# Selective state-space (Mamba-2 style) block followed by a quantised feed-forward layer

A Trainium2 kernel in raw Bass, and a series of changes to it. Each change is traced through the code, then its result is given.

The main part walks eight batches in 16 slots each, one slot per pair of heads, and every engine runs each stage of a slot at a fixed lag (`LAG_SSD` = 4, `LAG_M` = 5, `LAG_STATE` = 6, `LAG_Y` = 7). For each slot SP loads three rows into one of four places of `spread`: two decay rows and one row of running products. Vector scans the decay rows into `lm` and copies the chunk-end products into `pend`, GpSimd multiplies the product row into `cdec`, and TensorE forms the slot's y from these and the chunk states in `hpk`. Engines are ordered only by counting semaphores, and `after` turns a batch and an index into the count to wait for. A feed-forward stage then works on the block's output.

## The inputs

The reference program's inputs, by name, type and shape:

~~~text
L0_attn_hidden_states: float32 [8, 512, 128]
L0_attn_norm_w: float32 [128]
L0_attn_in_proj_w: float32 [128, 5152]
L0_attn_conv_w: float32 [3072, 4]
L0_attn_conv_b: float32 [3072]
L0_attn_dt_bias: float32 [32]
L0_attn_A_log: float32 [32]
L0_attn_D: float32 [32]
L0_attn_gate_norm_w: float32 [2048]
L0_attn_out_proj_w: float32 [2048, 128]
L0_ffn_ln1_g: float32 [128]
L0_ffn_ln1_b: float32 [128]
L0_ffn_w1: float32 [512, 128]
L0_ffn_b1: float32 [512]
L0_ffn_ln2_g: float32 [512]
L0_ffn_ln2_b: float32 [512]
L0_ffn_w2: float32 [128, 512]
L0_ffn_b2: float32 [128]
~~~

## The kernel

This version passes the check below. Parts that the changes do not touch are left out, as marked.

~~~python
from contextlib import ExitStack
import numpy as np
import concourse.bass as bass
from concourse import mybir
F32 = mybir.dt.float32
F32R = mybir.dt.float32r
BF16 = mybir.dt.bfloat16
ALU = mybir.AluOpType
ACT = mybir.ActivationFunctionType
AX_X = mybir.AxisListType.X
P = 128
NB, S, DM = 8, 512, 128
H, HP, G, NS, KW = 32, 64, 8, 64, 4
DI = H * HP
CH = S // P
NCH = NB * CH
UNITS, R = G // 2, 4
SLOTS = UNITS * R
TILES = 10
CONVS = 6
HID = 512
HT = HID // P
EPS = 1e-5
MAGIC = 1.5 * 2.0 ** 23
Z0, X0, B0, C0, DT0 = 0, DI, 2 * DI, 2 * DI + G * NS, 2 * DI + 2 * G * NS
DPROJ = DT0 + H
PLAN = [[2], [3, 4], [0, 1], [5]]
CONV_ORDER = [(q, t) for q in range(UNITS) for r in range(R) for t in PLAN[r]]
NCONV = len(CONV_ORDER)
def tap_numbers():
    found, n = {}, 0
    for q in range(UNITS):
        for r in range(R):
            for shift in range(1, KW):
                for t in PLAN[r]:
                    found[q, t, shift] = n
                    n += 1
    return found
TAP = tap_numbers()
NTAP = len(TAP)
LAG_SSD, LAG_M, LAG_STATE, LAG_Y, LAG_SUM, LAG_VAR, LAG_FACTOR, LAG_NORM, LAG_OUT = 4, 5, 6, 7, 8, 12, 13, 14, 15
NXW = 2 * (CH - 1)
SUM_SLOTS, QUANT_SLOTS, QUANT_END = (5, 6), (6, 7), 12
EARLY_STEPS = {12: -2, 13: -1, 14: 0}
XN_SLOT = 7
XO_SLOT = LAG_OUT
def back(b, n, lag):
    m = n - lag
    while m < 0:
        b, m = b - 1, m + SLOTS
    if isinstance(b, int) and not 0 <= b < NB:
        return None
    return b, m
def following(b):
    return None if isinstance(b, int) and b + 1 >= NB else b + 1
def misc_plan():
    plan = []
    for q in range(UNITS):
        for r in range(R):
            n = 4 * q + r
            plan.append((n, "xt", LAG_SSD, 0))
            plan.append((n, "s", LAG_STATE, 0))
            if r == 0:
                plan.append((n, "var", LAG_VAR, 0))
                plan += [(n, "cb", LAG_SSD, 0), (n, "cb", LAG_SSD, 1)]
            if r == 1:
                plan.append((n, "bt", LAG_M, 0))
# ... lines 68 to 73 left out
MISC = misc_plan()
DT_STEPS = 16
ROOT_STEPS = (2, 10)
EARLY_ROWS = {1: (1, 2), 2: (3, 4), 3: (5, 6, 7)}
PROJ = [(4 * q + r, t) for q in range(UNITS) for r in range(R) for t in PLAN[r] + ["z"]]
assert len(PROJ) % 2 == 0
FIRST_BANKS = (0, 4, 1, 5, 6, 7)
assert len(MISC) % 2 == 0
def log1p_series(degree=9):
    fit = np.polynomial.chebyshev.Chebyshev.interpolate(lambda x: np.log1p(0.5 + 0.5 * x) / (0.5 + 0.5 * x), degree)
    return [float(c) * 2.0 ** k for k, c in enumerate(np.polynomial.chebyshev.cheb2poly(fit.coef))]
def build(nc, hid_in, norm_w, in_w, conv_w, conv_b, dt_bias, a_log, d_skip, gnorm_w, out_w,
          ln1_g, ln1_b, w1, b1, ln2_g, ln2_b, w2, b2, out):
    ctx = ExitStack()
    with ctx:
        def sb(name, shape, dt=F32):
            return ctx.enter_context(nc.sbuf_tensor(name, shape, dt))
        def pb(name, shape, dt=F32):
            return ctx.enter_context(nc.psum_tensor(name, shape, dt))
        def sem(name):
            return ctx.enter_context(nc.semaphore(name))
# ... lines 95 to 116 left out
        dt_all = sb("dt_all", [P, NCH, H])
        spread = sb("spread", [P, R, 3, S])
        da_dram = nc.dram_tensor("decay_scratch", (H, NB * S), F32, kind="Internal").ap()
        pr_dram = nc.dram_tensor("product_scratch", (H, NB * S), F32, kind="Internal").ap()
        xn_dram = nc.dram_tensor("xn_scratch", (P, NCH, DM), F32, kind="Internal").ap()
        res_dram = nc.dram_tensor("residual_scratch", (P, NCH, DM), F32, kind="Internal").ap()
        x1_dram = nc.dram_tensor("x1_scratch", (P, NCH, DM), F32, kind="Internal").ap()
# ... lines 124 to 134 left out
        cdec = sb("cdec", [P, 4, S])
        pend = sb("pend", [P, 4, CH])
        xw = sb("xw", [P, 2, CH - 1, P])
        hpk = sb("hpk", [P, 2, CH - 1, NS])
# ... lines 139 to 146 left out
        def xn_of(ring, b):
            return ring[:, bass.ds(b % 2, 1), :].rearrange("p a s -> p (a s)")
        def chan_of(q, t):
            return 0 if t == 0 else 1 + (CONVS - 1) * (q % 2) + t - 1
        bank = [pb(f"bank{i}", [P, S]) for i in range(8)]
        proj_bank, ident_bank, misc_bank, y_bank, out_bank = bank[0:2], bank[3], bank[4:6], (bank[6], bank[2]), bank[7]
        def tile_bank(b, n, t):
            if isinstance(b, int) and b == 0 and n < R and t != "z":
                return bank[FIRST_BANKS[CONV_ORDER.index((0, t))]]
            return proj_bank[PROJ.index((n, t)) % 2]
# ... lines 157 to 205 left out
        rows_stored = [sem("rows_stored_even"), sem("rows_stored_odd")]
        spread_loaded = [sem(f"spread_loaded_{i}") for i in range(R)]
        wo_scaled = sem("wo_scaled")
        proj_ready = sem("proj_ready")
# ... lines 210 to 229 left out
        scanned = sem("scanned")
        cdec_done = sem("cdec_done")
        pend_done = sem("pend_done")
        m_done = sem("m_done")
        s_ready = sem("s_ready")
        hstep = sem("hstep")
        y_ready = sem("y_ready")
        skipped = sem("skipped")
        gated_done = sem("gated_done")
# ... lines 239 to 283 left out
        def after(eng, s, per, b, i):
            if isinstance(b, int) and b * per + i + 1 <= 0:
                return
            eng.wait_ge(s, b * per + (i + 1))
        def xdt_there(eng, b, m):
            after(eng, xdt_done, 2 * CH * SLOTS, b, 2 * CH * (m + 1) - 1)
        def raw_t(i):
            return work[:, 1024 * i:1024 * i + 1024].rearrange("p (c d) -> p c d", d=DM)
# ... lines 292 to 311 left out
        def ffn_steps(step, loop):
            step(1, 1, 0)
            with loop(1, NB // 2 - 1) as k:
                step(k * 2, 0, k)
                step(k * 2 + 1, 1, k)
            for i in range(NB - 2, NB + 2):
                step(i, i % 2, i // 2)
        def early(step, b, n):
            if b == NB and n in EARLY_STEPS:
                i = EARLY_STEPS[n]
                step(i, i % 2, i // 2)
        def there(i, shift):
            return not isinstance(i, int) or 0 <= i + shift < NB
        def reach(eng, s, value, per, more=0):
            if isinstance(value, int) and value * per + more <= 0:
                return
            eng.wait_ge(s, value * per + more)
        def tile_sources(q):
            found = []
            bsrc = raw_w2[:, P * q:P * q + P]
            csrc = raw_w2[:, G * NS + P * q:G * NS + P * q + P]
            found.append((0, (bsrc, lambda w: w[:, q, 0, :])))
            found.append((1, (csrc, lambda w: w[:, q, 1, :])))
            for t0, at in ((2, X0), (CONVS, Z0)):
                src = raw_w[:, at + 512 * q:at + 512 * q + 512].rearrange("p (a r d) -> p r a d", a=2, r=R)
                found.append((t0, (src, lambda w, t0=t0: w[:, q, t0:t0 + R, :].rearrange("p r (a d) -> p r a d", a=2))))
            return found
        NSMALL = 2 + 2 * UNITS * 4 + 4 + 4
        def misc_position(kind, n, k=0):
            return [j for j, x in enumerate(MISC) if x[0] == n and x[1] == kind][k]
        def misc_of(kind, n, k=0):
            return misc_bank[misc_position(kind, n, k) % 2][:, :]
        block = ctx.enter_context(nc.Block())
        @block.sync
        def _(sp):
# ... lines 347 to 353 left out
            with nc.allow_non_contiguous_dma(reason="small parameters"):
                sp.dma_start(dtb[:, :], dt_bias.rearrange("(o h) -> o h", o=1).broadcast_to([P, H])).then_inc(small_loaded, 16)
                sp.dma_start(alog[:, :], a_log.rearrange("(o h) -> o h", o=1).broadcast_to([P, H])).then_inc(small_loaded, 16)
                for a in range(2):
                    half = slice(HP * a, HP * a + HP)
                    for q in range(UNITS):
                        sp.dma_start(cw[half, q, 2:CONVS, :],
                                     conv_w[0:DI].rearrange("(q a r p) k -> q a p r k", q=UNITS, a=2, r=R)[q, a]).then_inc(small_loaded, 16)
                        sp.dma_start(cb_bias[half, q, 2:CONVS],
                                     conv_b[0:DI].rearrange("(q a r p) -> q a p r", q=UNITS, a=2, r=R)[q, a]).then_inc(small_loaded, 16)
                        sp.dma_start(gnw[half, R * q:R * q + R],
                                     gnorm_w.rearrange("(q a r p) -> q a p r", q=UNITS, a=2, r=R)[q, a]).then_inc(small_loaded, 16)
                        sp.dma_start(dskip[half, R * q:R * q + R],
                                     d_skip.rearrange("(q a r) -> q a r", q=UNITS, a=2)[q, a:a + 1].broadcast_to([HP, R])).then_inc(small_loaded, 16)
                for t, at in ((0, DI), (1, DI + G * NS)):
                    sp.dma_start(cw[:, :, t, :], conv_w[at:at + G * NS].rearrange("(q p) k -> p q k", p=P)).then_inc(small_loaded, 16)
                    sp.dma_start(cb_bias[:, :, t], conv_b[at:at + G * NS].rearrange("(q p) -> p q", p=P)).then_inc(small_loaded, 16)
                sp.dma_start(fg1[:, :], ln1_g.rearrange("(p o) -> p o", o=1)).then_inc(small_loaded, 16)
                sp.dma_start(fb1[:, :], ln1_b.rearrange("(p o) -> p o", o=1)).then_inc(small_loaded, 16)
                sp.dma_start(fg2[:, :], ln2_g.rearrange("(t p) -> p t", p=P)).then_inc(small_loaded, 16)
                sp.dma_start(fb2[:, :], ln2_b.rearrange("(t p) -> p t", p=P)).then_inc(small_loaded, 16)
            for a in range(2):
                src = out_w.rearrange("(q a r p) d -> a p q r d", q=UNITS, a=2, r=R)[a]
                for q in range(UNITS):
                    sp.dma_start(w_out[HP * a:HP * a + HP, R * q:R * q + R, :], src[:, q]).then_inc(wo_loaded, 16)
            for i in range(4):
                sp.wait_ge(xn_done, i + 1)
                sp.dma_start(xn_dram[:, 8 * i:8 * i + 8, :], raw_t(i)).then_inc(xn_stored, 16)
            for i in range(4):
                sp.wait_ge(resid, i + 1)
                sp.dma_start(res_dram[:, 8 * i:8 * i + 8, :], xg[i]).then_inc(res_stored, 16)
            sp.wait_ge(res_stored, 64)
            sp.wait_ge(xn_stored, 64)
            def store_rows(i):
                sp.wait_ge(rows_ready, i + 1)
                sp.dma_start(da_dram[:, S * i:S * i + S], da_stage[i % 2]).then_inc(rows_stored[i % 2], 16)
                sp.dma_start(pr_dram[:, S * i:S * i + S], pr_stage[i % 2]).then_inc(rows_stored[i % 2], 16)
            def spread_rows(b, m):
                q, r = divmod(m, R)
                tok = bass.ds(b * S, S)
                after(sp, cdec_done, SLOTS, b, m - R)
                after(sp, pend_done, SLOTS, b, m - R)
                head = 8 * q + r
                sp.dma_start(spread[:, r, 0:2, :], da_dram[head:head + 5:4, tok].unsqueeze(0).broadcast_to([P, 2, S])).then_inc(spread_loaded[r], 16)
                for a in range(2):
                    sp.dma_start(spread[HP * a:HP * a + HP, r, 2, :],
                                 pr_dram[head + 4 * a:head + 4 * a + 1, tok].broadcast_to([HP, S])).then_inc(spread_loaded[r], 16)
            def residual_turn(b):
                if not (isinstance(b, int) and b < 2):
                    sp.wait_ge(x1_done, b - 1)
                    sp.dma_start(x1_dram[:, bass.ds((b - 2) * CH, CH), :], r_stage[:, :, :]).then_inc(x1_stored, 16)
                    sp.wait_ge(x1_stored, (b - 1) * 16)
                sp.dma_start(r_stage[:, :, :], res_dram[:, bass.ds((b - 1) * CH, CH), :]).then_inc(res_loaded, 16)
            def slot(b, n):
                if n == 0 and following(b) is not None:
                    sp.wait_ge(xnt_ready, b + 1)
                    sp.dma_start(xn_stage[:, :, :], xn_dram[:, bass.ds((b + 1) * CH, CH), :]).then_inc(staged, 16)
                if n == 2 and not (isinstance(b, int) and b == 0):
                    residual_turn(b)
                spread_rows(b, n)
            store_rows(0)
            sp.wait_ge(rows_stored[0], 32)
            for n in range(R):
                slot(0, n)
            for i in range(1, NB):
                store_rows(i)
            for k in range(2):
                sp.wait_ge(rows_stored[k], 32 * NB // 2)
            for n in range(R, SLOTS):
                slot(0, n)
            for n in range(SLOTS):
                slot(1, n)
            with sp.Fori(2, NB - 1) as b:
                for n in range(SLOTS):
                    slot(b, n)
            for n in range(SLOTS):
                slot(NB - 1, n)
            residual_turn(NB)
            sp.wait_ge(silu_done, NB * NCONV)
            sp.dma_start(qw[:, 0, :].rearrange("p (t d) -> p t d", d=DM), w1.rearrange("(t p) d -> p t d", p=P)).then_inc(q_load, 16)
            sp.dma_start(qw[:, 1, :], w2).then_inc(q_load, 16)
            def load(i, par):
                reach(sp, f_xn, i, CH, CH)
                sp.dma_start(fx[:, par, :, :], x1_dram[:, bass.ds((i + 2) * CH, CH), :]).then_inc(f_loaded[par], 16)
            def step(i, par, k):
                if there(i, 2) and not (isinstance(i, int) and i <= 1):
                    load(i, par)
            sp.wait_ge(m_done, NB * SLOTS)
            sp.wait_ge(y_ready, NB * SLOTS)
            for i in range(-2, 0):
                load(i, i % 2)
# ... lines 445 to 455 left out
        def _(gp):
# ... lines 457 to 478 left out
            def slot(b, n):
# ... lines 480 to 487 left out
                if back(b, n, LAG_NORM) is not None:
# ... lines 489 to 492 left out
                    gp.tensor_tensor(gated[:, v % 2, m % R, :], gated[:, v % 2, m % R, :], rbs[:, :], ALU.mult).then_inc(normed, 1)
                if back(b, n, LAG_SSD) is not None:
                    bb, m = back(b, n, LAG_SSD)
                    if m % R == 0:
                        after(gp, silu_done, NCONV, bb, CONV_ORDER.index((m // R, 1)))
                    after(gp, spread_loaded[m % R], 48 * UNITS, bb, 48 * (m // R) + 47)
                    after(gp, y_ready, SLOTS, bb, m - R)
                    gp.tensor_tensor(cdec[:, m % R, :], spread[:, m % R, 2, :], chan[:, chan_of(m // R, 1), :], ALU.mult).then_inc(cdec_done, 1)
                ssd = back(b, n, LAG_M)
                if ssd is not None:
                    bb, m = ssd
                    mq, mr = divmod(m, R)
                    after(gp, cb_copied, 2 * UNITS, bb, 2 * mq + 1)
# ... lines 506 to 518 left out
            def step(i, par, k):
# ... lines 520 to 531 left out
                if there(i, -1):
                    if isinstance(i, int) and i == 1:
                        gp.wait_ge(b_load, 32)
                    rest = fres[:, bass.ds((i - 1) * CH, CH), :]
                    gp.tensor_tensor(rest, rest, bias2[:, :].unsqueeze(1).broadcast_to([P, CH, DM]), ALU.add).then_inc(f_xb, 1)
            for n in range(SLOTS):
                slot(0, n)
# ... lines 539 to 548 left out
        def _(act):
# ... lines 550 to 555 left out
            for b in range(NB):
                if b == 1:
                    act.wait_ge(w2_loaded, 32)
                    act.activation(raw_w2, raw_w2, ACT.Copy, scale=nw[:, :]).then_inc(w_norm, 1)
                act.wait_ge(xn_t, b + 1)
                if b >= 2:
                    act.wait_ge(dt_mm, b - 1)
                act.activation(xn_cm[b % 2][:, :], bank[b % 2][:, :], ACT.Copy).then_inc(xn_copied, 1)
            act.wait_ge(xnt_ready, 1)
            act.activation(xn_hi[:, 0, :], bank[6][:, :], ACT.Copy).then_inc(hi_done, 1)
            act.wait_ge(dt_raw, 2)
            act.activation(wk[1], wk[0], ACT.Abs).then_inc(raw_parts, 1)
            act.wait_ge(raw_parts, 1)
            act.activation(wk[1], wk[1], ACT.Exp, scale=-1.0).then_inc(dtstep_a, 1)
            act.wait_ge(dt_aux, 2)
            act.activation(aexp[:, :, :], aexp[:, :, :], ACT.Exp).then_inc(dtstep_a, 1)
            act.wait_ge(w_loaded, 16)
            act.activation(raw_w, raw_w, ACT.Copy, scale=nw[:, :]).then_inc(w_norm, 1)
            act.wait_ge(w_norm, 2)
            for q in range(UNITS):
                for t0, src in tile_sources(q):
                    act.activation(src[1](w_hi), src[0], ACT.Copy).then_inc(whi, 1)
            act.wait_ge(wo_loaded, 16 * 2 * UNITS)
            act.wait_ge(small_loaded, NSMALL * 16)
            for k in range(SLOTS):
                act.activation(w_out[:, k, :], w_out[:, k, :], ACT.Copy, scale=gnw[:, k:k + 1]).then_inc(wo_scaled, 1)
            act.wait_ge(dtstep_v, DT_STEPS)
            act.activation(wk[4], wk[4], ACT.Exp, scale=-1.0).then_inc(dtstep_a, 1)
            act.wait_ge(dtstep_a, 3)
            act.wait_ge(xn_stored, 64)
            def rows(i):
                act.wait_ge(da_t, i + 1)
                if i >= 2:
                    act.wait_ge(rows_stored[i % 2], 32 * (i // 2))
                act.activation(da_stage[i % 2], bank[2][0:H, :], ACT.Copy).then_inc(da_copied, 1)
            rows(0)
            act.wait_ge(res_stored, 64)
            def slot(b, n):
                q, r = divmod(n, R)
                real = not (isinstance(b, int) and b == NB)
                weigh = back(b, n, LAG_M)
                if weigh is not None:
                    bb, m = weigh
                    mr = m % R
                    after(act, scanned, 2 * SLOTS, bb, 2 * m + 1)
                    xdt_there(act, bb, m)
                    after(act, s_ready, SLOTS, bb, m - 2)
                    for c in range(CH - 1):
                        for a in range(2):
                            half = slice(HP * a, HP * a + HP)
                            act.activation(xw[:, mr % 2, c, half], xdt[:, mr, P * c + HP * a:P * c + HP * a + HP], ACT.Copy,
                                           scale=lm[:, mr, a, P * c + P - 1:P * c + P]).then_inc(xw_done, 1)
                if real:
                    for t in PLAN[r]:
                        ci = CONV_ORDER.index((q, t))
                        after(act, proj_ready, NCONV, b, ci)
                        after(act, silu_done, NCONV, b, ci - 4)
                        act.activation(conv[:, ci % 4, :], tile_bank(b, n, t)[:, :], ACT.Identity,
                                       scale=cw[:, q, t, KW - 1:KW], bias=cb_bias[:, q, t:t + 1]).then_inc(acc_init, 1)
                prev = back(b, n, 1)
                if prev is not None:
                    bb, m = prev
                    pq, prr = divmod(m, R)
                    for t in PLAN[prr]:
                        i = CONV_ORDER.index((pq, t))
                        after(act, tap, NTAP, bb, TAP[pq, t, KW - 1])
                        if t == 0:
                            after(act, bt_ready, UNITS, bb, pq - 1)
                            after(act, cb_ready, 2 * UNITS, bb, 2 * (pq - 1) + 1)
                        elif t == 1:
                            after(act, cdec_done, SLOTS, bb, 4 * (pq - 2) + 3)
                        else:
                            after(act, skipped, SLOTS, bb, 4 * (pq - 2) + t - 2)
                        act.activation(chan[:, chan_of(pq, t), :], conv[:, i % 4, :], ACT.Silu).then_inc(silu_done, 1)
                ssd = back(b, n, LAG_SSD)
                if isinstance(b, int) and (b, n) == (0, LAG_SUM):
                    for k in range(2):
                        act.wait_ge(rows_stored[k], 32 * NB // 2)
                if ssd is not None:
                    bb, m = ssd
                    after(act, xt_ready, SLOTS, bb, m)
                    after(act, y_ready, SLOTS, bb, m - 4)
                    for c in range(CH):
                        for a in range(2):
                            at = P * c + HP * a
                            head = 8 * (m // R) + 4 * a + r
                            dt_h = dt_all[:, bass.ds(bb * CH + c, 1), head:head + 1].rearrange("p c h -> p (c h)")
                            act.activation(xdt[:, r, at:at + HP], misc_of("xt", n)[:, at:at + HP], ACT.Copy, scale=dt_h).then_inc(xdt_done, 1)
                yy = back(b, n, LAG_SUM)
                if yy is not None:
# ... lines 646 to 656 left out
                if r == 1 and back(b, n, LAG_FACTOR) is not None:
# ... lines 658 to 660 left out
                    after(act, rbc_ready, UNITS, bb, v - 1)
                    act.activation(rexp[:, :, :], rtok[:, :].unsqueeze(2).broadcast_to([P, 2 * CH, HP]), ACT.Copy).then_inc(rexp_done, 1)
                if n == XN_SLOT and following(b) is not None:
                    after(act, xnt_ready, 1, b, 1)
                    act.activation(xn_of(xn_hi, following(b)), misc_of("xn", n), ACT.Copy).then_inc(hi_done, 1)
                if n == XO_SLOT - 1 and back(b, n, SLOTS) is not None:
                    bb, _ = back(b, n, SLOTS)
                    after(act, out_step, SLOTS, bb, SLOTS - 1)
                    after(act, xo_ready, 1, bb, -1)
                    act.activation(ocm[:, :], out_bank[:, :], ACT.Copy).then_inc(out_copied, 1)
                if r == 0 and back(b, n, LAG_VAR) is not None:
                    bb, m = back(b, n, LAG_VAR)
# ... lines 673 to 677 left out
                if r == 1 and back(b, n, LAG_M) is not None:
# ... lines 679 to 681 left out
                    after(act, s_ready, SLOTS, bb, m - 1)
                    act.activation(bt[:, :, :], misc_of("bt", n).rearrange("p (c d) -> p c d", c=CH), ACT.Copy).then_inc(bt_copied, 1)
                if ssd is not None:
                    bb, m = ssd
                    after(act, z_ready, SLOTS, bb, m)
                    after(act, gated_done, SLOTS, bb, m - 4)
                    act.activation(gate[:, m % R, :], tile_bank(b, n, "z")[:, :], ACT.Silu).then_inc(gate_done, 1)
                if r == 0 and ssd is not None:
                    bb, m = ssd
                    v = m // R
                    for a in range(2):
                        after(act, cb_ready, 2 * UNITS, bb, 2 * v + a)
                        after(act, m_done, SLOTS, bb, m - 1)
                        act.activation(cbs[:, a, :], misc_of("cb", n, a), ACT.Copy).then_inc(cb_copied, 1)
                if r == 1 and back(b, n, LAG_FACTOR) is not None:
                    bb, m = back(b, n, LAG_FACTOR)
                    v = m // R
                    after(act, rbc_ready, UNITS, bb, v)
                    after(act, normed, SLOTS, bb, 4 * v - 1)
                    act.activation(rbs[:, :], misc_of("rbc", n), ACT.Copy).then_inc(rbc_copied, 1)
            def step(i, par, k):
                if there(i, 0):
# ... lines 704 to 728 left out
            for b in (NB - 1, NB):
                for n in range(SLOTS):
# ... lines 731 to 735 left out
                    if (b, n) == (NB, QUANT_END):
                        for k in range(2):
                            act.wait_ge(q_t, k + 1)
                            act.activation((w1t, w2t)[k][:, :], bank[2 + k][:, :], ACT.Copy).then_inc(q_copied, 1)
                    early(step, b, n)
            act.wait_ge(xo_ready, NB)
# ... lines 742 to 744 left out
        def _(dve):
            V = nc.vector
            for i in range(4):
# ... lines 748 to 752 left out
                V.tensor_tensor(xc[i], xg[i],
                                stat[:, 32 + 8 * i:40 + 8 * i].unsqueeze(2).broadcast_to([P, 8, DM]),
                                ALU.subtract).then_inc(cent, 1)
            for i in range(4):
# ... lines 757 to 760 left out
            def rchain(ins):
                nonlocal step
                step += 1
                ins.then_inc(rstep_v, 1)
                dve.wait_ge(rstep_v, step)
# ... lines 766 to 781 left out
            def scaled(out, i, factor):
                return V.tensor_tensor(out, xc[i], factor[:, 8 * i:8 * i + 8].unsqueeze(2).broadcast_to([P, 8, DM]), ALU.mult)
            for i in range(4):
                scaled(raw_t(i), i, r12).then_inc(xn_done, 1)
# ... lines 786 to 793 left out
            def chain(ins):
                nonlocal step
                step += 1
                ins.then_inc(dtstep_v, 1)
                dve.wait_ge(dtstep_v, step)
            dve.wait_ge(dt_mm, NB)
            raw3 = wk[0].rearrange("p (c h) -> p c h", h=H)
            for k in range(2):
                V.tensor_tensor(raw3[:, 16 * k:16 * k + 16, :], bank[2 + k][:, :].rearrange("p (c h) -> p c h", h=H),
                                dtb[:, :].unsqueeze(1).broadcast_to([P, 16, H]), ALU.add).then_inc(dt_raw, 1)
            dve.wait_ge(hi_done, 1)
            V.tensor_tensor(xn_lo[:, 0, :], bank[6][:, :], xn_hi[:, 0, :].bitcast(F32), ALU.subtract).then_inc(lo_done, 1)
# ... lines 806 to 822 left out
            def rows(i):
                dve.wait_ge(da_copied, i + 1)
                if i >= 2:
                    dve.wait_ge(rows_stored[i % 2], 32 * (i // 2))
                for c in range(CH):
                    tok = slice(P * c, P * c + P)
                    V.tensor_tensor_scan(pr_stage[i % 2][:, tok], da_stage[i % 2][:, tok], zeros[:, :], 1.0,
                                         ALU.mult, ALU.add).then_inc(pr_scan, 1)
                dve.wait_ge(pr_scan, CH * (i + 1))
                V.memset(da_stage[i % 2].rearrange("p (c i) -> p c i", c=CH)[:, :, 0:1], 0.0).then_inc(rows_ready, 1)
            rows(0)
            dve.wait_ge(res_stored, 64)
            dve.wait_ge(xn_stored, 64)
            def slot(b, n):
                q, r = divmod(n, R)
                real = not (isinstance(b, int) and b == NB)
                ssd, state, yy = back(b, n, LAG_SSD), back(b, n, LAG_STATE), back(b, n, LAG_Y)
                def scans():
                    bb, m = ssd
                    after(dve, y_ready, SLOTS, bb, m - 4)
                    if isinstance(bb, int) and (bb, m) == (0, 0):
                        dve.wait_ge(wlo, 4 * UNITS)
                        dve.wait_ge(ident_ready, 1)
                    after(dve, spread_loaded[m % R], 48 * UNITS, bb, 48 * (m // R) + 47)
                    for a in range(2):
                        V.tensor_tensor_scan(lm[:, m % R, a, :], spread[:, m % R, a, :], ident_bank[:, :], 0.0,
                                             ALU.mult, ALU.add).then_inc(scanned, 1)
                def taps(shift):
                    for t in PLAN[r]:
                        ci = CONV_ORDER.index((q, t))
                        if shift == 1:
                            after(dve, acc_init, NCONV, b, ci)
                        else:
                            after(dve, tap, NTAP, b, TAP[q, t, shift - 1])
                        V.scalar_tensor_tensor(out=conv[:, ci % 4, shift:S], in0=tile_bank(b, n, t)[:, 0:S - shift],
                                               scalar=cw[:, q, t, KW - 1 - shift:KW - shift],
                                               in1=conv[:, ci % 4, shift:S], op0=ALU.mult, op1=ALU.add).then_inc(tap, 1)
                def state_step(c):
                    bb, m = state
                    sbank = misc_of("s", n)
                    if c == 0:
                        after(dve, s_ready, SLOTS, bb, m)
                        after(dve, y_ready, SLOTS, bb, m - 2)
                        V.tensor_copy(hpk[:, m % 2, 0, :], sbank[:, 0:NS]).then_inc(hstep, 1)
                    else:
                        after(dve, hstep, 3 * SLOTS, bb, 3 * m + c - 1)
                        V.scalar_tensor_tensor(out=hpk[:, m % 2, c, :], in0=hpk[:, m % 2, c - 1, :],
                                               scalar=pend[:, m % R, c:c + 1], in1=sbank[:, NS * c:NS * c + NS],
                                               op0=ALU.mult, op1=ALU.add).then_inc(hstep, 1)
                def chunk_products():
                    bb, m = ssd
                    V.tensor_copy(pend[:, m % R, :].unsqueeze(2),
                                  spread[:, m % R, 2, :].rearrange("p (c i) -> p c i", c=CH)[:, :, P - 1:P]).then_inc(pend_done, 1)
                def skip():
                    bb, m = yy
                    v, mr = divmod(m, R)
                    after(dve, y_ready, SLOTS, bb, m)
                    after(dve, out_step, SLOTS, bb, m - 8)
                    V.scalar_tensor_tensor(out=gated[:, v % 2, mr, :], in0=chan[:, chan_of(v, 2 + mr), :],
                                           scalar=dskip[:, m:m + 1], in1=y_bank[m % 2][:, :],
                                           op0=ALU.mult, op1=ALU.add).then_inc(skipped, 1)
                one_tile = len(PLAN[r]) == 1
                if ssd is not None:
                    scans()
                if real:
                    taps(1)
                if state is not None and not one_tile:
                    state_step(0)
                if real:
                    taps(2)
                if state is not None:
                    state_step(0 if one_tile else 1)
                if real:
                    taps(3)
                if state is not None:
                    state_step(1 if one_tile else 2)
                if ssd is not None:
                    chunk_products()
                if state is not None and one_tile:
                    state_step(2)
                if yy is not None:
                    skip()
                if n == XN_SLOT and following(b) is not None:
                    after(dve, hi_done, 1, b, 1)
                    V.tensor_tensor(xn_of(xn_lo, following(b)), misc_of("xn", n), xn_of(xn_hi, following(b)).bitcast(F32),
                                    ALU.subtract).then_inc(lo_done, 1)
                if n == XO_SLOT and back(b, n, SLOTS) is not None:
                    bb, _ = back(b, n, SLOTS)
                    after(dve, xo_ready, 1, bb, 0)
                    dve.wait_ge(res_loaded, bb * 16 + 16)
                    xs = r_stage[:, :, :]
                    V.tensor_tensor(xs, misc_of("xo", n).rearrange("p (c d) -> p c d", d=DM), xs, ALU.add).then_inc(x1_done, 1)
            def step(i, par, k):
                def last_aggr(mv, bn, s):
                    V.bn_aggr(mv[:, CH - 1, :], bn[:, CH - 1, :]).then_inc(s, 1)
                if there(i, 2):
                    for c in range(CH):
                        if c == 0:
                            reach(dve, f_loaded[par], k, 16, 32)
                            reach(dve, f_xn, i, CH, 2 * CH)
                        else:
                            reach(dve, f_xstats, i, CH, 2 * CH + c)
                        V.bn_stats(bn_x[:, c, :], fx[:, par, c, :]).then_inc(f_xstats, 1)
                        if c > 0:
                            V.bn_aggr(mv_x[:, c - 1, :], bn_x[:, c - 1, :]).then_inc(f_xaggr, 1)
                    reach(dve, f_xstats, i, CH, 3 * CH)
                    if not there(i, 0):
                        last_aggr(mv_x, bn_x, f_xaggr)
                if there(i, 0):
                    for c in range(CH):
                        reach(dve, f_mm1, i, CH, c + 1)
                        reach(dve, f_gelu, i, CH, c + 1 - CH)
                        if isinstance(i, int) and i == 0:
                            dve.wait_ge(b1_load, 16)
                        V.tensor_tensor(fh[:, c, :], h_bank[c][:, :], bias1[:, :], ALU.add).then_inc(f_h, 1)
                        if c == 0 and there(i, 2):
                            last_aggr(mv_x, bn_x, f_xaggr)
                if there(i, -1):
# ... lines 941 to 959 left out
                def result():
                    if there(i, -2):
                        reach(dve, f_mm2, i, 1, -1)
                        reach(dve, f_xb, i, 1, -1)
                        place = fres[:, bass.ds((i - 2) * CH, CH), :]
                        V.tensor_tensor(place, bank[5][:, :].rearrange("p (c d) -> p c d", d=DM), place, ALU.add).then_inc(f_out, 1)
                def normalise_hidden():
                    if there(i, -1):
                        reach(dve, f_hr, i, 1)
                        for c in range(CH):
                            V.tensor_scalar(fge[:, 1 - par, c, :], fge[:, 1 - par, c, :], mv_h[:, c, 0:1], r_h[:, c:c + 1],
                                            ALU.subtract, ALU.mult).then_inc(f_nrm, 1)
# ... lines 972 to 986 left out
                def qchain(ins):
                    nonlocal qn
                    qn += 1
                    ins.then_inc(q_step, 1)
                    dve.wait_ge(q_step, qn)
# ... lines 992 to 1015 left out
        def _(pe):
            MM, TR = nc.tensor.matmul, nc.tensor.transpose
            pe.wait_ge(consts, 8)
            def transpose_xn(src, dst):
                for c in range(CH):
                    last = TR(dst[:, P * c:P * c + P], src[:, c, :], ident)
                last.then_inc(xnt_ready, 1)
            def dt_products(b):
                pe.wait_ge(xn_copied, b + 1)
                pe.wait_ge(w_norm, 1)
                for c in range(CH):
                    at = H * (CH * (b % 4) + c)
                    last = MM(bank[2 + b // 4][:, at:at + H], xn_cm[b % 2][:, P * c:P * c + P], w_dt, start=True, stop=True)
                last.then_inc(dt_mm, 1)
# ... lines 1030 to 1042 left out
            def rows(i):
                if i >= 1:
                    pe.wait_ge(da_copied, i)
                for c in range(CH):
                    at = (CH * i + c) * H
                    last = TR(bank[2][0:H, P * c:P * c + P], wk[4][:, at:at + H], ident)
                last.then_inc(da_t, 1)
            MM(ident_bank[:, :], ident, ident4[:, :], start=True, stop=True).then_inc(ident_ready, 1)
            rows(0)
            def misc_free(b, n, kind, k=0):
# ... lines 1053 to 1074 left out
                elif pkind == "s":
                    after(pe, hstep, 3 * SLOTS, wb, 3 * wm + 2)
                elif pkind == "var":
                    after(pe, var_copied, UNITS, wb, wm // R)
                elif pkind == "rbc":
                    after(pe, rbc_copied, UNITS, wb, wm // R)
                elif pkind == "xo":
                    xdt_there(pe, bb, pn - LAG_SSD)
                    after(pe, x1_done, 1, wb, 0)
            def proj_free(b, i):
                bb = b
                while True:
# ... lines 1087 to 1091 left out
                    pn, pt = PROJ[i]
                    who = back(bb, pn, LAG_SSD if pt == "z" else 0)
                    if who is not None:
                        break
# ... lines 1096 to 1113 left out
            def slot(b, n):
                q, r = divmod(n, R)
                real = not (isinstance(b, int) and b == NB)
                ssd = back(b, n, LAG_SSD)
                if isinstance(b, int) and b == 0 and r == 0:
                    pe.wait_ge(wlo, 4 * (q + 1))
# ... lines 1120 to 1122 left out
                if isinstance(b, int) and (b, n) == (0, LAG_OUT):
                    pe.wait_ge(wo_scaled, SLOTS)
                if ssd is not None:
                    bb, m = ssd
                    mq, mr = divmod(m, R)
                    after(pe, silu_done, NCONV, bb, CONV_ORDER.index((mq, 2 + mr)))
# ... lines 1129 to 1155 left out
                if yy is not None:
                    bb, m = yy
                    mr = m % R
                    after(pe, m_done, SLOTS, bb, m)
                    after(pe, hstep, 3 * SLOTS, bb, 3 * m + 2)
                    after(pe, cdec_done, SLOTS, bb, m)
                    after(pe, skipped, SLOTS, bb, m - 2)
                    for c in range(CH):
# ... lines 1164 to 1168 left out
                    for c in range(1, CH):
                        tok = slice(P * c, P * c + P)
                        for a in range(2):
                            half = slice(HP * a, HP * a + HP)
                            last = MM(y_bank[m % 2][half, tok], hpk[half, m % 2, c - 1, :], cdec[half, mr, tok], start=False, stop=(c == CH - 1))
                    last.then_inc(y_ready, 1)
                if r == 0 and back(b, n, LAG_VAR) is not None:
                    bb, m = back(b, n, LAG_VAR)
# ... lines 1177 to 1182 left out
                if r == 1 and back(b, n, LAG_M) is not None:
# ... lines 1184 to 1188 left out
                    last.then_inc(bt_ready, 1)
                if ssd is not None:
                    project(b, n, "z", ssd)
                if r == 0 and ssd is not None:
                    bb, m = ssd
                    v = m // R
                    after(pe, silu_done, NCONV, bb, CONV_ORDER.index((v, 1)))
# ... lines 1196 to 1274 left out
_INS = ["L0_attn_hidden_states", "L0_attn_norm_w", "L0_attn_in_proj_w", "L0_attn_conv_w", "L0_attn_conv_b",
# ... lines 1276 to 1278 left out
def kernel(**inputs):
# ... lines 1280 to 1283 left out
    for name in _INS:
        a = np.ascontiguousarray(inputs[name])
        arrays[f"in_{name}"] = a
        args.append(nc.dram_tensor(f"in_{name}", a.shape, mybir.dt.from_np(a.dtype), kind="ExternalInput").ap())
    out = nc.dram_tensor("out_tokens", (NB, S, DM), F32, kind="ExternalOutput").ap()
# ... lines 1289 to 1292 left out
~~~

## The check

Each version is built for the chip and then run in the instruction-level simulator with its race detector on. The run must end, and the outputs must be finite and agree with the reference within bounds. A version can fail by a data race (a PSUM bank conflict among them), a semaphore race, a deadlock, NaN or inf, wrong values, a read of memory that it has not written, or a refusal by the build. The simulator fills memory that was never written with NaN and refuses most reads of bytes that still belong to an earlier tile.

## Change 1, to the kernel above

~~~diff
--- before.py
+++ after.py
@@ -391,8 +391,7 @@
             def spread_rows(b, m):
                 q, r = divmod(m, R)
                 tok = bass.ds(b * S, S)
-                after(sp, cdec_done, SLOTS, b, m - R)
-                after(sp, pend_done, SLOTS, b, m - R)
+                after(sp, y_ready, SLOTS, b, m - R)
                 head = 8 * q + r
                 sp.dma_start(spread[:, r, 0:2, :], da_dram[head:head + 5:4, tok].unsqueeze(0).broadcast_to([P, 2, S])).then_inc(spread_loaded[r], 16)
                 for a in range(2):
@@ -594,6 +593,12 @@
                 q, r = divmod(n, R)
                 real = not (isinstance(b, int) and b == NB)
                 weigh = back(b, n, LAG_M)
+                if back(b, n, LAG_SSD) is not None:
+                    bb, m = back(b, n, LAG_SSD)
+                    after(act, spread_loaded[r], 48 * UNITS, bb, 48 * (m // R) + 47)
+                    after(act, hstep, 3 * SLOTS, bb, 3 * (m - R) + 2)
+                    act.activation(pend[:, r, :].unsqueeze(2), spread[:, r, 2, :].rearrange("p (c i) -> p c i", c=CH)[:, :, P - 1:P],
+                                   ACT.Copy).then_inc(pend_done, 1)
                 if weigh is not None:
                     bb, m = weigh
                     mr = m % R
@@ -861,6 +866,7 @@
                     bb, m = state
                     sbank = misc_of("s", n)
                     if c == 0:
+                        after(dve, pend_done, SLOTS, bb, m)
                         after(dve, s_ready, SLOTS, bb, m)
                         after(dve, y_ready, SLOTS, bb, m - 2)
                         V.tensor_copy(hpk[:, m % 2, 0, :], sbank[:, 0:NS]).then_inc(hstep, 1)
@@ -869,10 +875,6 @@
                         V.scalar_tensor_tensor(out=hpk[:, m % 2, c, :], in0=hpk[:, m % 2, c - 1, :],
                                                scalar=pend[:, m % R, c:c + 1], in1=sbank[:, NS * c:NS * c + NS],
                                                op0=ALU.mult, op1=ALU.add).then_inc(hstep, 1)
-                def chunk_products():
-                    bb, m = ssd
-                    V.tensor_copy(pend[:, m % R, :].unsqueeze(2),
-                                  spread[:, m % R, 2, :].rearrange("p (c i) -> p c i", c=CH)[:, :, P - 1:P]).then_inc(pend_done, 1)
                 def skip():
                     bb, m = yy
                     v, mr = divmod(m, R)
@@ -896,8 +898,6 @@
                     taps(3)
                 if state is not None:
                     state_step(1 if one_tile else 2)
-                if ssd is not None:
-                    chunk_products()
                 if state is not None and one_tile:
                     state_step(2)
                 if yy is not None:
~~~

The change moves the copy into `pend` from the Vector queue to the Scalar queue, adds a `pend_done` wait in `state_step`, and makes `spread_rows` wait on `y_ready` alone. Two things are to be checked: whether `y_ready` for slot `m - R` implies that every reader of that `spread` slot has finished, and whether the new waits on `spread_loaded`, `hstep` and `pend_done` can always be met.

`spread_rows(b, m)` now awaits the y of slot k = m - 4. That place of `spread` had two scans on Vector, the `cdec` product on GpSimd and the `pend` copy on Scalar as readers. Before y of k, PE waits on `cdec_done` for k and on `hstep` index 3k + 2, the last state step of k. `state_step(0)` waits on `pend_done` for k, so the copy is covered. The scans sit in Vector slot k + 4, and Scalar's `weigh` awaits `scanned` for k before it fills `xw`. The state steps sit in Vector slot k + 6, behind the scans in a queue that the Trainium skill's PSUM page calls strict FIFO, so the last `hstep` covers both scans.

Scalar slot n copies slot n - 4. Its `spread_loaded[r]` count, 48 per load, needs `y_ready` of n - 8, made in PE slot n - 1. The `hstep` wait concerns n - 8 too, and that y already required it. `scans()` and the `cdec` product already wait on the same load and y. That `hstep` comes from Vector slot n - 2, and its `pend_done` from Scalar slot n - 4. These three waits point only to earlier slots, so no circle closes.

Verdict: it passes the check.

Result: the version passed the check.

## Change 2, on top of change 1

~~~diff
--- before.py
+++ after.py
@@ -391,7 +391,7 @@
             def spread_rows(b, m):
                 q, r = divmod(m, R)
                 tok = bass.ds(b * S, S)
-                after(sp, y_ready, SLOTS, b, m - R)
+                after(sp, cdec_done, SLOTS, b, m - R)
                 head = 8 * q + r
                 sp.dma_start(spread[:, r, 0:2, :], da_dram[head:head + 5:4, tok].unsqueeze(0).broadcast_to([P, 2, S])).then_inc(spread_loaded[r], 16)
                 for a in range(2):
~~~

The change makes `spread_rows` wait on `cdec_done` for slot `m - R` in place of `y_ready`. Two things are to be checked: whether the Scalar copy into `pend` has finished reading `spread[:, r, 2, :]` before the reload, and whether both scans into `lm` have finished reading `spread[:, r, 0:2, :]` by then.

The Scalar copy for slot 0 is the first activation of Scalar slot 4, and it waits on `spread_loaded[0]` at 48. `cdec_done` is incremented by GpSimd, whose product waits on the same 48 and on `silu_done` at 5. The fifth silu is a Scalar activation of slot 3, ahead of the copy, so `cdec_done` does not cover the copy. The DMAs into row 2 are issued second in `spread_rows`, however, so the DMA into rows 0:2 meets its readers first.

Those readers are the two scans that open Vector slot 4. For m = 4, `spread_rows` waits only for `cdec_done` at 1. The fifth silu presupposes the taps of tile 1, which Vector issues in slot 2; the taps of slot 3 and the scans follow them. The scans of slot 0 also wait on `wlo` and `ident_ready`, which the product does not.

So the load lands, GpSimd finishes, `cdec_done` becomes 1, and SP writes the decays of heads 8 and 12 over `spread[:, 0, 0:2, :]` while Vector may not have scanned it. The scans increment `scanned`, which `spread_rows` never awaits. Write and read are unordered.

Verdict: it fails with a data race.

Result: the version failed with a data race.

~~~text
RaceCondition: Single-core race (core 0)
WRITE(spread) without proper synchronization with prior op READ(spread) which is DVE instruction #121, but this WRITE is only synchronized with DVE instructions through #117. The current op is SDMA packets on HWDGE queue of SP (qSPDynamicHW) engines 0,1,2,3,4,5,6,7,8,9,10,11,12,13,14,15 (#94 on engine 0).
Prior Instruction I-5477 : DVE TensorScalarPtr wait:S[spread_loaded_0]>=48 out=[dt.float32@lm_set:[[4096, 128], [1, 512]]] in=[dt.float32@spread_set:[[6144, 128], [1, 512]], 0, dt.float32@bank3_set:[[512, 128], [1, 512]]] op0=AluOpType.mult reverse0=False op1=AluOpType.add reverse1=False apply_transpose=False is_tensor_scalar_addr=False is_scalar_tensor_tensor=True is_tensor_tensor_scan=True negate_second_output=False  update:S[scanned]++1
[cut]
~~~

## Change 3, on top of change 1

~~~diff
--- before.py
+++ after.py
@@ -391,7 +391,8 @@
             def spread_rows(b, m):
                 q, r = divmod(m, R)
                 tok = bass.ds(b * S, S)
-                after(sp, y_ready, SLOTS, b, m - R)
+                after(sp, cdec_done, SLOTS, b, m - R)
+                after(sp, pend_done, SLOTS, b, m - R)
                 head = 8 * q + r
                 sp.dma_start(spread[:, r, 0:2, :], da_dram[head:head + 5:4, tok].unsqueeze(0).broadcast_to([P, 2, S])).then_inc(spread_loaded[r], 16)
                 for a in range(2):
~~~

The change makes `spread_rows` wait on `cdec_done` and `pend_done` for slot `m - R` in place of `y_ready`. Two things are to be checked: whether these two counts together imply that the scans into `lm` have finished reading `spread[:, r, 0:2, :]`, and whether they imply that the `cdec` product and the `pend` copy have finished reading `spread[:, r, 2, :]`.

The scans that read `spread[:, 0, 0:2, :]` for slot 0 open Vector slot 4 and increment `scanned`. `cdec_done` reaches 1 on GpSimd, after `spread_loaded[0]` at 48 and `silu_done` at 5. That silu presupposes the taps of tile 1, which Vector issues in slot 2. `pend_done` reaches 1 on Scalar, by the first activation of its slot 4, after `spread_loaded[0]` at 48; its `hstep` index is -10, so `after` skips that wait. Scalar's own wait on `scanned` for slot 0 belongs to `weigh`, one slot later.

Neither count therefore contains the scans. For m = 4 the load lands, GpSimd and Scalar finish their reads, and both counts stand at 1. SP then writes the next decays into `spread[:, 0, 0:2, :]`, while Vector may still be in the taps of slot 3 or in the scans.

The readers of row 2 are the `cdec` product and the `pend` copy. Each increments its own semaphore on completion, and both are awaited, so row 2 is safe. Rows 0:2 are overwritten with no order against the scans.

Verdict: it fails with a data race.

Result: the version failed with a data race.

~~~text
RaceCondition: Single-core race (core 0)
WRITE(spread) without proper synchronization with prior op READ(spread) which is DVE instruction #121, but this WRITE is only synchronized with DVE instructions through #117. The current op is SDMA packets on HWDGE queue of SP (qSPDynamicHW) engines 0,1,2,3,4,5,6,7,8,9,10,11,12,13,14,15 (#94 on engine 0).
Prior Instruction I-5537 : DVE TensorScalarPtr wait:S[spread_loaded_0]>=48 out=[dt.float32@lm_set:[[4096, 128], [1, 512]]] in=[dt.float32@spread_set:[[6144, 128], [1, 512]], 0, dt.float32@bank3_set:[[512, 128], [1, 512]]] op0=AluOpType.mult reverse0=False op1=AluOpType.add reverse1=False apply_transpose=False is_tensor_scalar_addr=False is_scalar_tensor_tensor=True is_tensor_tensor_scan=True negate_second_output=False  update:S[scanned]++1
[cut]
~~~

## Change 4, to the kernel above

~~~diff
--- before.py
+++ after.py
@@ -392,7 +392,6 @@
                 q, r = divmod(m, R)
                 tok = bass.ds(b * S, S)
                 after(sp, cdec_done, SLOTS, b, m - R)
-                after(sp, pend_done, SLOTS, b, m - R)
                 head = 8 * q + r
                 sp.dma_start(spread[:, r, 0:2, :], da_dram[head:head + 5:4, tok].unsqueeze(0).broadcast_to([P, 2, S])).then_inc(spread_loaded[r], 16)
                 for a in range(2):
@@ -861,6 +860,7 @@
                     bb, m = state
                     sbank = misc_of("s", n)
                     if c == 0:
+                        after(dve, pend_done, SLOTS, bb, m)
                         after(dve, s_ready, SLOTS, bb, m)
                         after(dve, y_ready, SLOTS, bb, m - 2)
                         V.tensor_copy(hpk[:, m % 2, 0, :], sbank[:, 0:NS]).then_inc(hstep, 1)
~~~

The change drops the `pend_done` wait from `spread_rows`, leaving `cdec_done`, and adds a `pend_done` wait at the first step of `state_step`. Two things are to be checked: whether the `pend_done` count awaited in `state_step` is reached by instructions earlier in the Vector queue, and whether `cdec_done` for slot `m - R` implies that the scans and `chunk_products` have finished reading that `spread` slot.

`chunk_products` for slot m runs in Vector slot m + 4 and raises `pend_done` to `b * 16 + m + 1`. `state_step(0)` for the same m runs in Vector slot m + 6 and awaits exactly that count. The increment stands two slots earlier in the same queue, so the new wait is always met.

`cdec_done` is raised by the GpSimd product. For slot 0 that product waits on `spread_loaded[0]` at 48 and `silu_done` at 5, and the fifth silu presupposes the taps of tile 1, issued in Vector slot 2. Vector scans slot 0 at the head of slot 4, after the taps of slot 3 and after waits on `wlo` and `ident_ready`. GpSimd can finish before that.

With `cdec_done` at 1, SP enters `spread_rows` for m = 4 and writes `spread[:, 0, 0:2, :]`, which nothing orders after the scans. `chunk_products`, later in Vector slot 4, is equally uncovered, but it reads row 2, which the later DMAs overwrite; the scans' rows are hit first. The new wait holds back Vector, not SP.

Verdict: it fails with a data race.

Result: the version failed with a data race.

~~~text
RaceCondition: Single-core race (core 0)
WRITE(spread) without proper synchronization with prior op READ(spread) which is DVE instruction #121, but this WRITE is only synchronized with DVE instructions through #117. The current op is SDMA packets on HWDGE queue of SP (qSPDynamicHW) engines 0,1,2,3,4,5,6,7,8,9,10,11,12,13,14,15 (#94 on engine 0).
Prior Instruction I-5291 : DVE TensorScalarPtr wait:S[spread_loaded_0]>=48 out=[dt.float32@lm_set:[[4096, 128], [1, 512]]] in=[dt.float32@spread_set:[[6144, 128], [1, 512]], 0, dt.float32@bank3_set:[[512, 128], [1, 512]]] op0=AluOpType.mult reverse0=False op1=AluOpType.add reverse1=False apply_transpose=False is_tensor_scalar_addr=False is_scalar_tensor_tensor=True is_tensor_tensor_scan=True negate_second_output=False  update:S[scanned]++1
[cut]
~~~
